# Conditional low-part matmuls for the V and output projections, driven by weight-remainder flags computed on chip, with a new output-weight staging schedule

A Trainium2 kernel in raw Bass, reviewed for correctness before it was run.

## The reference

~~~python
import numpy as np
import jax
import jax.numpy as jnp
def _softmax(x, axis=-1):
    return jax.nn.softmax(x, axis=axis)
def _gelu(x):
    return jax.nn.gelu(x, approximate=True)
def _silu(x):
    return jax.nn.silu(x)
def _sigmoid(x):
    return jax.nn.sigmoid(x)
def _layernorm(x, axis=-1, eps=1e-05):
    m = jnp.mean(x, axis=axis, keepdims=True)
    v = jnp.var(x, axis=axis, keepdims=True)
    return (x - m) / jnp.sqrt(v + eps)
def _scatter_add(tgt, idx, src, axis=0):
    return tgt.at[idx].add(src)
def _segment_sum(src, seg, n):
    return jax.ops.segment_sum(src, seg, n)
kernel_name = 'mk_decoder_postln_d1_seqx_r4_2cb7d6'
def setup_inputs(seed: int=0):
    np.random.seed(seed)
    _w = jnp.asarray
    def _rec_inputs():
        import jax
        import jax.numpy as jnp
        _rk = jax.random.key(seed)
        x = -0.000125 + 0.9999 * jax.random.normal(jax.random.fold_in(_rk, 1), (2, 512, 512), jnp.float32)
        _lenS = 512 - jax.random.randint(jax.random.fold_in(_rk, 7), (2,), 0, max(1, 512 // 4) + 1, jnp.int32)
        _lenS2 = 1024 - jax.random.randint(jax.random.fold_in(_rk, 8), (2,), 0, max(1, 1024 // 4) + 1, jnp.int32)
        _ctx_2048P = jax.random.normal(jax.random.fold_in(_rk, 11), (2, 16, 512), jnp.float32)
        _ctx_2048c = jax.random.dirichlet(jax.random.fold_in(_rk, 511), 0.3 * jnp.ones((16,), jnp.float32), (2, 1024))
        _ctx_2048t = jnp.einsum('bsk,bkd->bsd', _ctx_2048c, _ctx_2048P)
        _ctx_2048t = _ctx_2048t * jax.lax.rsqrt(jnp.mean(jnp.square(_ctx_2048t)) + 1e-12) * 0.953939
        ctx_2048 = 0.00139358 + 0.999369 * (_ctx_2048t + 0.3 * jax.random.normal(jax.random.fold_in(_rk, 611), (2, 1024, 512), jnp.float32))
        return (x, ctx_2048)
    x, ctx_2048 = _rec_inputs()
    def _L0_attn_setup():
        import jax, jax.numpy as jnp
        import numpy as np
        BLOCK = 32
        NUM_HEADS = 16
        HEAD_DIM = 128
        FP4_GRID = jnp.array([0.0, 0.5, 1.0, 1.5, 2.0, 3.0, 4.0, 6.0], dtype=jnp.float32)
        def quantize_to_mxfp4(w, block_size=BLOCK):
            D, F = w.shape
            blocks = w.reshape(D // block_size, block_size, F)
            amax = jnp.max(jnp.abs(blocks), axis=1)
            e = jnp.floor(jnp.log2(jnp.maximum(amax, 1e-12) / 6.0))
            scale = jnp.exp2(e)
            v = blocks / scale[:, None, :]
            idx = jnp.argmin(jnp.abs(jnp.abs(v)[..., None] - FP4_GRID), axis=-1)
            codes = jnp.sign(v) * FP4_GRID[idx]
            return (codes.reshape(D, F).astype(jnp.float32), scale.astype(jnp.float32))
        def _mxfp4_matmul(x, codes, scales, block_size=BLOCK):
            w = codes * jnp.repeat(scales, block_size, axis=0)
            return x @ w
        key = jax.random.key(seed)
        ks = jax.random.split(key, 9)
        B, S, D = (2, 512, 512)
        feat = NUM_HEADS * HEAD_DIM
        x = jax.random.normal(ks[0], (B, S, D), dtype=jnp.float32)
        def make_w(k, din, dout):
            w = jax.random.normal(k, (din, dout), dtype=jnp.float32) * (1.0 / np.sqrt(din))
            return quantize_to_mxfp4(w, BLOCK)
        wq_codes, wq_scales = make_w(ks[1], D, feat)
        wk_codes, wk_scales = make_w(ks[2], D, feat)
        wv_codes, wv_scales = make_w(ks[3], D, feat)
        wo_codes, wo_scales = make_w(ks[4], feat, D)
        bq = jnp.zeros((feat,), jnp.float32)
        bk = jnp.zeros((feat,), jnp.float32)
        bv = jnp.zeros((feat,), jnp.float32)
        bo = jnp.zeros((D,), jnp.float32)
        return {'x': x, 'wq_codes': wq_codes, 'wq_scales': wq_scales, 'bq': bq, 'wk_codes': wk_codes, 'wk_scales': wk_scales, 'bk': bk, 'wv_codes': wv_codes, 'wv_scales': wv_scales, 'bv': bv, 'wo_codes': wo_codes, 'wo_scales': wo_scales, 'bo': bo}
    _L0_attn_all = _L0_attn_setup()
    _L0_attn_in = {k: v for k, v in _L0_attn_all.items() if k in ('wq_codes', 'wq_scales', 'bq', 'wk_codes', 'wk_scales', 'bk', 'wv_codes', 'wv_scales', 'bv', 'wo_codes', 'wo_scales', 'bo')}
    del _L0_attn_all
    def _L0_xattn_setup():
        import jax, jax.numpy as jnp
        import numpy as np
        key = jax.random.key(seed)
        k = jax.random.split(key, 6)
        B, S, D, NKV = (4, 1024, 512, 64)
        inv = D ** (-0.5)
        return {'x': jax.random.normal(k[0], (B, S, D), jnp.float32), 'W_qkv': jax.random.normal(k[1], (3 * D, D), jnp.float32) * inv, 'W_o': jax.random.normal(k[2], (D, D), jnp.float32) * inv, 'beta_q': jnp.array(1.0, jnp.float32), 'beta_k': jnp.array(1.0, jnp.float32), 'gate': jnp.array(0.0, jnp.float32), 'log_tau': jnp.array(0.0, jnp.float32), 'K_mem': jax.random.normal(k[3], (B, NKV, D), jnp.float32), 'V_mem': jax.random.normal(k[4], (B, NKV, D), jnp.float32), 'clip_k': 54}
    _L0_xattn_all = _L0_xattn_setup()
    _L0_xattn_in = {k: v for k, v in _L0_xattn_all.items() if k in ('W_qkv', 'W_o', 'beta_q', 'beta_k', 'gate', 'log_tau')}
    del _L0_xattn_all
    def _L0_ffn_setup():
        import jax, jax.numpy as jnp
        import numpy as np
        HIDDEN = 512
        INTER = 2048
        BATCH, LOCAL_SEQ = (2, 1024)
        key = jax.random.key(seed)
        k1, k2, k3 = jax.random.split(key, 3)
        h_shard = jax.random.normal(k1, (BATCH, LOCAL_SEQ, HIDDEN), dtype=jnp.float32)
        w_gate_up = jax.random.normal(k2, (2 * INTER, HIDDEN), dtype=jnp.float32) * 0.02
        w_down = jax.random.normal(k3, (HIDDEN, INTER), dtype=jnp.float32) * 0.02
        return {'h_shard': h_shard, 'w_gate_up': w_gate_up, 'w_down': w_down}
    _L0_ffn_all = _L0_ffn_setup()
    _L0_ffn_in = {k: v for k, v in _L0_ffn_all.items() if k in ('w_gate_up', 'w_down')}
    del _L0_ffn_all
    return {'x': x, 'ctx_2048': ctx_2048, 'L0_attn_wq_codes': _L0_attn_in['wq_codes'], 'L0_attn_wq_scales': _L0_attn_in['wq_scales'], 'L0_attn_bq': _L0_attn_in['bq'], 'L0_attn_wk_codes': _L0_attn_in['wk_codes'], 'L0_attn_wk_scales': _L0_attn_in['wk_scales'], 'L0_attn_bk': _L0_attn_in['bk'], 'L0_attn_wv_codes': _L0_attn_in['wv_codes'], 'L0_attn_wv_scales': _L0_attn_in['wv_scales'], 'L0_attn_bv': _L0_attn_in['bv'], 'L0_attn_wo_codes': _L0_attn_in['wo_codes'], 'L0_attn_wo_scales': _L0_attn_in['wo_scales'], 'L0_attn_bo': _L0_attn_in['bo'], 'L0_xattn_W_qkv': _L0_xattn_in['W_qkv'], 'L0_xattn_W_o': _L0_xattn_in['W_o'], 'L0_xattn_beta_q': _L0_xattn_in['beta_q'], 'L0_xattn_beta_k': _L0_xattn_in['beta_k'], 'L0_xattn_gate': _L0_xattn_in['gate'], 'L0_xattn_log_tau': _L0_xattn_in['log_tau'], 'L0_ffn_w_gate_up': _L0_ffn_in['w_gate_up'], 'L0_ffn_w_down': _L0_ffn_in['w_down']}
def reference(x, ctx_2048, L0_attn_wq_codes, L0_attn_wq_scales, L0_attn_bq, L0_attn_wk_codes, L0_attn_wk_scales, L0_attn_bk, L0_attn_wv_codes, L0_attn_wv_scales, L0_attn_bv, L0_attn_wo_codes, L0_attn_wo_scales, L0_attn_bo, L0_xattn_W_qkv, L0_xattn_W_o, L0_xattn_beta_q, L0_xattn_beta_k, L0_xattn_gate, L0_xattn_log_tau, L0_ffn_w_gate_up, L0_ffn_w_down):
    import jax
    import jax.numpy as jnp
    def _L0_attn_ref(x, wq_codes, wq_scales, bq, wk_codes, wk_scales, bk, wv_codes, wv_scales, bv, wo_codes, wo_scales, bo):
        import jax, jax.numpy as jnp
        import numpy as np
        BLOCK = 32
        NUM_HEADS = 16
        HEAD_DIM = 128
        FP4_GRID = jnp.array([0.0, 0.5, 1.0, 1.5, 2.0, 3.0, 4.0, 6.0], dtype=jnp.float32)
        def quantize_to_mxfp4(w, block_size=BLOCK):
            D, F = w.shape
            blocks = w.reshape(D // block_size, block_size, F)
            amax = jnp.max(jnp.abs(blocks), axis=1)
            e = jnp.floor(jnp.log2(jnp.maximum(amax, 1e-12) / 6.0))
            scale = jnp.exp2(e)
            v = blocks / scale[:, None, :]
            idx = jnp.argmin(jnp.abs(jnp.abs(v)[..., None] - FP4_GRID), axis=-1)
            codes = jnp.sign(v) * FP4_GRID[idx]
            return (codes.reshape(D, F).astype(jnp.float32), scale.astype(jnp.float32))
        def _mxfp4_matmul(x, codes, scales, block_size=BLOCK):
            w = codes * jnp.repeat(scales, block_size, axis=0)
            return x @ w
        B, S, D = x.shape
        q = _mxfp4_matmul(x, wq_codes, wq_scales) + bq
        k = _mxfp4_matmul(x, wk_codes, wk_scales) + bk
        v = _mxfp4_matmul(x, wv_codes, wv_scales) + bv
        q = q.reshape(B, S, NUM_HEADS, HEAD_DIM)
        k = k.reshape(B, S, NUM_HEADS, HEAD_DIM)
        v = v.reshape(B, S, NUM_HEADS, HEAD_DIM)
        scores = jnp.einsum('bqhd,bkhd->bhqk', q, k) / jnp.sqrt(jnp.float32(HEAD_DIM))
        attn = jax.nn.softmax(scores, axis=-1)
        out = jnp.einsum('bhqk,bkhd->bqhd', attn, v).reshape(B, S, NUM_HEADS * HEAD_DIM)
        return _mxfp4_matmul(out, wo_codes, wo_scales) + bo
    def _L0_xattn_ref(x, W_qkv, W_o, beta_q, beta_k, gate, log_tau, K_mem, V_mem, clip_k):
        import jax, jax.numpy as jnp
        import numpy as np
        D = x.shape[-1]
        scale = D ** (-0.5)
        qkv = x @ W_qkv.T
        Q = qkv[..., :D]
        alpha = jax.nn.sigmoid(gate)
        tau = jnp.exp(log_tau)
        coef = (alpha * beta_q + (1.0 - alpha) * beta_k) * scale * tau
        scores = coef * jnp.einsum('bsd,bnd->bsn', Q, K_mem)
        scores = scores - jnp.max(scores, axis=-1, keepdims=True)
        thr = jax.lax.top_k(scores, clip_k)[0][..., -1:]
        scores = jnp.where(scores < thr, -jnp.inf, scores)
        att = jax.nn.softmax(scores, axis=-1)
        out = jnp.einsum('bsn,bnd->bsd', att, V_mem)
        return out @ W_o.T
    def _L0_ffn_ref(h_shard, w_gate_up, w_down):
        import jax, jax.numpy as jnp
        import numpy as np
        HIDDEN = 512
        INTER = 2048
        BATCH, LOCAL_SEQ = (2, 1024)
        batch, local_seq, hidden = h_shard.shape
        gate_up = jnp.einsum('bsh,oh->bso', h_shard, w_gate_up)
        gate, up = jnp.split(gate_up, 2, axis=-1)
        h = jax.nn.silu(gate) * up
        out = jnp.einsum('bsi,hi->bsh', h, w_down)
        return out
    x = _layernorm(x + _L0_attn_ref(x, L0_attn_wq_codes, L0_attn_wq_scales, L0_attn_bq, L0_attn_wk_codes, L0_attn_wk_scales, L0_attn_bk, L0_attn_wv_codes, L0_attn_wv_scales, L0_attn_bv, L0_attn_wo_codes, L0_attn_wo_scales, L0_attn_bo), axis=-1)
    x = _layernorm(x + _L0_xattn_ref(x, L0_xattn_W_qkv, L0_xattn_W_o, L0_xattn_beta_q, L0_xattn_beta_k, L0_xattn_gate, L0_xattn_log_tau, ctx_2048, ctx_2048, 54), axis=-1)
    x = _layernorm(x + _L0_ffn_ref(x, L0_ffn_w_gate_up, L0_ffn_w_down), axis=-1)
    return x
_drawn_inputs = setup_inputs
def setup_inputs(seed=0):
    import zlib
    import numpy as np
    out = dict(_drawn_inputs(seed))
    spreads = {'L0_attn_bq': (0.0, 0.8),
     'L0_attn_bk': (0.0, 0.8),
     'L0_attn_bv': (0.0, 0.1),
     'L0_attn_bo': (0.0, 0.1)}
    factors = {'L0_attn_wq_scales': 2.869, 'L0_attn_wk_scales': 2.863}
    for name, (base, spread) in spreads.items():
        noise = np.random.default_rng([zlib.crc32(name.encode()), seed]).standard_normal(out[name].shape)
        drawn = base * np.exp(spread * noise) if base else spread * noise
        out[name] = jnp.asarray(drawn.astype(out[name].dtype))
    for name, factor in factors.items():
        out[name] = (out[name] * factor).astype(out[name].dtype)
    return out
~~~

## The kernel before

This version passed the check below.

Parts that the change does not touch are left out, as marked.

~~~python
from contextlib import ExitStack
import concourse.bass as bass
from concourse import mybir
F32 = mybir.dt.float32
F32R = mybir.dt.float32r
BF16 = mybir.dt.bfloat16
ALU = mybir.AluOpType
ACT = mybir.ActivationFunctionType
AX = mybir.AxisListType.X
NB, S, D = 2, 512, 512
NH, HD = 16, 128
SC = float(HD) ** -0.5
NK = 1024
TOPK = 54
NM = 16
EPS = 1e-5
class Queue:
    def __init__(self, sem):
        self.sem = sem
        self.items = []
        self.n = 0
    def add(self, fn, waits, inc):
        if inc:
            self.n += 1
        self.items.append((waits, fn, inc))
        return (self.sem, self.n)
    def emit(self, eng):
        reached = {}
        for waits, fn, inc in self.items:
            for sem, v in waits:
                if reached.get(id(sem), 0) < v:
                    reached[id(sem)] = v
                    eng.wait_ge(sem, v)
            if fn is None:
                continue
            ins = fn(eng)
            if inc:
                ins.then_inc(self.sem, 1)
def flat(ws):
    out = []
    for w in ws:
        if w is None:
            continue
        if isinstance(w, list):
            out += flat(w)
        else:
            out.append(w)
    return out
def decoder_layer(nc, xT, xn, wq, sq, wk, sk, wv, sv, wo, so, bqk, bv, bo,
                  xwq, xwo, ctxT, ctxn, scal, wg, wu, wd, out):
    with ExitStack() as top:
        def sem(name):
            return top.enter_context(nc.semaphore(name))
        pe, act, dve, pool = (Queue(sem(n)) for n in ("s_pe", "s_act", "s_dve", "s_pool"))
        sp = Queue(None)
        def op(q, fn, *waits):
            return q.add(fn, flat(waits), True)
        class Slot:
            def __init__(self, name):
                self.sem = sem(name)
                self.n = 0
            def load(self, dst, src, *waits):
                self.n += 1
                s = self.sem
                sp.add(lambda e: e.dma_start(dst, src).then_inc(s, 16), flat(waits), False)
                return (s, 16 * self.n)
        def mm(outp, pairs, *waits, start=True, stop=True, at={}):
            ws = flat(waits)
            k = len(pairs)
            for i, (a, b) in enumerate(pairs):
                st, sp_ = start and i == 0, stop and i == k - 1
                last = i == k - 1
                def f(e, a=a, b=b, st=st, sp_=sp_):
                    return e.matmul(outp, a, b, start=st, stop=sp_)
                tok = pe.add(f, (ws if i == 0 else []) + flat(at.get(i, [])), last)
            return tok
        def three(ah, al, bh, bl):
            return [(al, bh), (ah, bh), (ah, bl)]
        P = [top.enter_context(nc.psum_tensor(f"p{i}", [128, 512], F32)) for i in range(8)]
        def sbt(ctx, name, shape, dt=F32):
            return ctx.enter_context(nc.sbuf_tensor(name, shape, dt))
        acc = sbt(top, "acc", [128, 8, 512])
        ident = sbt(top, "ident", [128, 128])
        bqk_t = sbt(top, "bqk_t", [128, 32])
        bv_t = sbt(top, "bv_t", [128, 16])
        nms = sbt(top, "nms", [128, 4])
        rs = sbt(top, "rs", [128, 4])
        ri = sbt(top, "ri", [128, 4])
        dm = sbt(top, "dm", [128, 1])
        eps_t = sbt(top, "eps_t", [128, 1])
        sc_t = sbt(top, "sc_t", [128, 4])
        cf = sbt(top, "cf", [128, 8])
        st6 = sbt(top, "st6", [128, 8, 6])
        mv = sbt(top, "mv", [128, 8, 2])
        sd = sbt(top, "sd", [128, 8])
        rstd = sbt(top, "rstd", [128, 8])
        m8 = sbt(top, "m8", [128, 2, 8])
        nmx = sbt(top, "nmx", [128, 8])
        rsx = sbt(top, "rsx", [128, 8])
        rix = sbt(top, "rix", [128, 8])
        t_id0 = op(pool, lambda e: e.memset(ident[:, :], 0.0))
        t_id = op(pool, lambda e: e.affine_select(
            out=ident[:, :], in_=ident[:, :], compare_op=ALU.not_equal, fill=1.0, base=0,
            pattern=[[-1, 128]], channel_multiplier=1), t_id0)
        t_eps = op(pool, lambda e: e.memset(eps_t[:, :], EPS))
        R1 = sbt(top, "R1", [128, 3 * 4096], F32R)
        WV = sbt(top, "WV", [128, 2, 4, 512], F32R)
        V = sbt(top, "V", [128, 2, 2, 4, 512], F32R)
        XT = R1[:, 0:8192].rearrange("p (b x k c) -> p b x k c", b=2, x=2, k=4)
        WQK = R1[:, 8192:12288].rearrange("p (s w x k c) -> p s w x k c", s=2, w=2, x=2, k=4)
        RAW = sbt(top, "RAW", [128, 4, 512])
        SCL = sbt(top, "SCL", [128, 4, 512])
        SX0 = sbt(top, "SX0", [128, 1024])
        ph1 = ExitStack()
        QK = sbt(ph1, "QK", [128, 2, 2, 2, 512], F32R)
        PT = sbt(ph1, "PT", [128, 2, 4, 512], F32R)
        OT = sbt(ph1, "OT", [128, 4, 2, 512], F32R)
        WO = sbt(ph1, "WO", [128, 2, 2, 2, 512], F32R)
        PR = sbt(ph1, "PR", [128, 3, 512])
        BO = sbt(ph1, "BO", [128, 512])
        JK = sbt(ph1, "JK", [128, 2, 512], BF16)
        ph1.close()
        ph2 = ExitStack()
        C1 = sbt(ph2, "C1", [128, 8192], F32R)
        SX = sbt(ph2, "SX", [128, 7, 1024])
        SG = sbt(ph2, "SG", [128, 2, 512])
        CN = sbt(ph2, "CN", [128, 2, 2, 512], F32R)
        ph2.close()
        raw_s = [Slot(f"s_raw{i}") for i in range(4)]
        scl_s = [Slot(f"s_scl{i}") for i in range(4)]
        misc_s = Slot("s_misc")
        acc_s = [Slot(f"s_acc{b}") for b in range(2)]
        x_s = [Slot(f"s_x{i}") for i in range(8)]
        bo_s = Slot("s_bo")
        raw_free = [None] * 4
        npiece = [0]
        W = {}
        pend = []
        NJ = 32
        HB = [(2 * p + i, b) for p in range(6) for b in range(2) for i in range(2)]
        HB += [(12 + i, b) for b in range(2) for i in range(4)]
        WJ = []
        for j, (h, b) in enumerate(HB):
            WJ.append(WJ[j - 2] if j >= 2 and HB[j - 2][0] == h else j)
        AVEND = {(h // 4, b): j for j, (h, b) in enumerate(HB)}
        def piece_a(key, hi, lo, src, ssrc, sview, free, em, el):
            n = npiece[0]
            npiece[0] += 1
            k = n % 4
            td = raw_s[k].load(RAW[:, k, :], src, raw_free[k])
            ts = scl_s[k].load(SCL[:, k, 0:sview], ssrc, raw_free[k])
            raw = RAW[:, k, :]
            if sview == 128:
                rv = raw.rearrange("p (a c) -> p a c", a=4)
                sv_ = SCL[:, k, 0:128].unsqueeze(1).to_broadcast((128, 4, 128))
            else:
                rv, sv_ = raw, SCL[:, k, :]
            tm = op(em, lambda e: e.tensor_tensor(rv, rv, sv_, ALU.mult), td, ts)
            th = op(act, lambda e: e.activation(hi, raw, ACT.Copy), tm, free)
            def b():
                tl = op(el, lambda e: e.tensor_tensor(lo, raw, hi, ALU.subtract), th, free)
                raw_free[k] = tl
                W.setdefault(key, []).extend([th, tl])
            pend.append(b)
        def flush():
            while pend:
                pend.pop(0)()
        def prep_qk(j, w, em=None, el=None):
            h, s = HB[j][0], j % 2
            src, ss = ((wq, sq), (wk, sk))[w]
            hi = WQK[:, s, w, 0].rearrange("p a c -> p (a c)")
            lo = WQK[:, s, w, 1].rearrange("p a c -> p (a c)")
            piece_a(("qk", j, w), hi, lo, src[h], bc8(ss, h), 128, T.get(("proj", j - 2, w)),
                    em or pool, el or pool)
        def bc8(ss, h):
            return ss[:, h * 128:(h + 1) * 128].unsqueeze(1).to_broadcast((16, 8, 128))
        def prep_v(g, kt, em=None, el=None):
            ssrc = sv[:, g * 512:(g + 1) * 512].unsqueeze(1).to_broadcast((16, 8, 512))
            piece_a(("v", g), WV[:, 0, kt], WV[:, 1, kt], wv[g, kt], ssrc, 512,
                    T.get(("vproj", g - 1, 1)), em or pool, el or dve)
        def prep_o(h):
            s, i = (h // 2) % 2, h % 2
            ssrc = so[4 * h:4 * h + 4, :].unsqueeze(1).to_broadcast((4, 32, 512))
            piece_a(("o", h // 2), WO[:, s, i, 0], WO[:, s, i, 1], wo[h], ssrc, 512,
                    T.get(("woproj", h // 2 - 2, 1)), pool, pool)
        T = {}
        bank = [None] * 8
        nf = [0]
        def fbank():
            k = nf[0] % 3
            nf[0] += 1
            return k, P[5 + k][:, :]
        evac = []
        def proj_qk(j, w):
            b, s = HB[j][1], j % 2
            k, ps = fbank()
            pairs = []
            for kt in range(4):
                pairs += three(WQK[:, s, w, 0, kt], WQK[:, s, w, 1, kt], XT[:, b, 0, kt], XT[:, b, 1, kt])
            xt = T[("xt", b)]
            t = mm(ps, pairs, W[("qk", WJ[j], w)], bank[5 + k], at={3 * a: xt[2 * a:2 * a + 2] for a in range(4)})
            evac_qk(j, w, k, ps, t)
        def proj_first():
            (kq, pq), (kk, pk) = fbank(), fbank()
            for kt in range(4):
                xt = T[("xt", 0)][2 * kt:2 * kt + 2]
                tk = []
                for w, ps in ((0, pq), (1, pk)):
                    tk.append(mm(ps, three(WQK[:, 0, w, 0, kt], WQK[:, 0, w, 1, kt], XT[:, 0, 0, kt], XT[:, 0, 1, kt]),
                                 W[("qk", 0, w)], xt, start=kt == 0, stop=kt == 3))
            evac_qk(0, 0, kq, pq, tk[0])
            evac_qk(0, 1, kk, pk, tk[1])
        def evac_qk(j, w, k, ps, t):
            h, s = HB[j][0], j % 2
            T[("proj", j, w)] = t
            bias = bqk_t[:, w * 16 + h:w * 16 + h + 1]
            hi, lo = QK[:, s, w, 0], QK[:, s, w, 1]
            free = T.get(("S", 4 * (j - 2) + 3))
            th = op(act, lambda e: e.activation(hi, ps, ACT.Identity, bias=bias), t, free, T_BIAS)
            def lo_():
                tl = op(dve, lambda e: e.scalar_tensor_tensor(
                    out=lo, in0=ps, scalar=bias, in1=hi, op0=ALU.add, op1=ALU.subtract), th, free, T_BIAS)
                bank[5 + k] = [th, tl]
                T[("qk", j, w)] = [th, tl]
            evac.append(lo_)
        def proj_v(G, b, tt):
            k, ps = fbank()
            pairs = []
            for kt in range(4):
                c = slice(tt * 128, (tt + 1) * 128)
                pairs += three(XT[:, b, 0, kt, c], XT[:, b, 1, kt, c], WV[:, 0, kt], WV[:, 1, kt])
            wv_ = W[("v", G)]
            t = mm(ps, pairs, T[("xt", b)], bank[5 + k], at={3 * a: wv_[2 * a:2 * a + 2] for a in range(4)})
            if tt == 3:
                T[("vproj", G, b)] = t
            hi, lo = V[:, b, 0, tt], V[:, b, 1, tt]
            free = T[("AV", AVEND[G - 1, b])] if G else None
            th = op(act, lambda e: e.activation(hi, ps, ACT.Copy), t, free)
            def lo_():
                tl = op(dve, lambda e: e.tensor_tensor(lo, ps, hi, ALU.subtract), th, free)
                bank[5 + k] = [th, tl]
                T.setdefault(("v", G, b), []).extend([th, tl])
            evac.append(lo_)
        def proj_o(q, tt):
            k, ps = fbank()
            h, b = HB[2 * q]
            p = h // 2
            pairs = []
            for i in range(2):
                j = 2 * q + i
                c = slice(tt * 128, (tt + 1) * 128)
                pairs += three(OT[:, j % 4, 0, c], OT[:, j % 4, 1, c], WO[:, p % 2, i, 0], WO[:, p % 2, i, 1])
            t = mm(ps, pairs, W[("o", p)], T[("ot", 2 * q)], T[("ot", 2 * q + 1)], bank[5 + k])
            if tt == 3:
                T[("woproj", p, b)] = T[("otfree", q)] = t
            a = acc[:, b * 4 + tt]
            def add_():
                r = b * 4 + tt
                ta = op(dve, lambda e: e.tensor_tensor(a, ps, a, ALU.add), t, T[("acc", r)])
                bank[5 + k] = ta
                T[("acc", r)] = ta
            evac.append(add_)
        def scores(i):
            j, qt = divmod(i, 4)
            s = j % 2
            c = slice(qt * 128, (qt + 1) * 128)
            ps = P[i % 2][:, :]
            T[("S", i)] = mm(ps, three(QK[:, s, 0, 0, c], QK[:, s, 0, 1, c], QK[:, s, 1, 0], QK[:, s, 1, 1]),
                             T[("qk", j, 0)], T[("qk", j, 1)], T.get(("exp", i - 2)))
            m = nms[:, i % 4:i % 4 + 1]
            tm = op(dve, lambda e: e.tensor_scalar(JK[:, i % 2, :], ps, -SC, None, ALU.mult, ALU.min, accum_out=m),
                    T[("S", i)], T.get(("max", i - 2)), T.get(("exp", i - 4)))
            T[("max", i)] = tm
        def softexp(i):
            ps = P[i % 2][:, :]
            m = nms[:, i % 4:i % 4 + 1]
            T[("exp", i)] = op(act, lambda e: e.activation(
                PR[:, i % 3, :], ps, ACT.Exp, bias=m, scale=SC, accum_out=rs[:, i % 4:i % 4 + 1]),
                T[("max", i)], T.get(("T", i - 3)), T.get(("rec", i - 4)))
        def recip(i):
            T[("rec", i)] = op(dve, lambda e: e.reciprocal(ri[:, i % 4:i % 4 + 1], rs[:, i % 4:i % 4 + 1]),
                               T[("exp", i)], T.get(("norm", i - 4)))
        def norm(i):
            p = PR[:, i % 3, :]
            T[("norm", i)] = op(dve, lambda e: e.tensor_scalar(p, p, ri[:, i % 4:i % 4 + 1], None, ALU.mult),
                                T[("rec", i)])
        def transp(i):
            j, qt = divmod(i, 4)
            tp = P[2 + i % 2][:, :]
            free = T.get(("Tev", i - 2))
            for kt in range(4):
                c = slice(kt * 128, (kt + 1) * 128)
                t = pe.add(lambda e, c=c: e.transpose(tp[:, c], PR[:, i % 3, c], ident[:, :]),
                           flat([T[("norm", i)], free, t_id]) if kt == 0 else [], kt == 3)
            T[("T", i)] = t
            c = slice(qt * 128, (qt + 1) * 128)
            tv = tp.rearrange("p (a c) -> p a c", a=4)
            hi, lo = PT[:, 0, :, c], PT[:, 1, :, c]
            fr = T.get(("AV", j - 1))
            th = op(act, lambda e: e.activation(hi, tv, ACT.Copy), t, fr)
            def lo_():
                tl = op(dve, lambda e: e.tensor_tensor(lo, tv, hi, ALU.subtract), th, fr)
                T[("Tev", i)] = [th, tl]
            evac.append(lo_)
        def av(j):
            h, b = HB[j]
            G, hh = h // 4, h % 4
            c = slice(hh * 128, (hh + 1) * 128)
            pairs = []
            for kt in range(4):
                pairs += three(V[:, b, 0, kt, c], V[:, b, 1, kt, c], PT[:, 0, kt], PT[:, 1, kt])
            ps = P[4][:, :]
            t = mm(ps, pairs, T[("v", G, b)], [T[("Tev", 4 * j + q)] for q in range(4)], T.get(("ot", j - 1)))
            T[("AV", j)] = t
            bias = bv_t[:, h:h + 1]
            hi, lo = OT[:, j % 4, 0], OT[:, j % 4, 1]
            fr = T.get(("otfree", j // 2 - 2))
            th = op(act, lambda e: e.activation(hi, ps, ACT.Identity, bias=bias), t, fr, T_BIAS)
            def lo_():
                tl = op(dve, lambda e: e.scalar_tensor_tensor(
                    out=lo, in0=ps, scalar=bias, in1=hi, op0=ALU.add, op1=ALU.subtract), th, fr, T_BIAS)
                T[("ot", j)] = [th, tl]
            evac.append(lo_)
        def evacs():
            while evac:
                evac.pop(0)()
        t_x = {}
        def load_x(b, kt):
            t_x[b, kt] = x_s[4 * b + kt].load(acc[:, 4 * b + kt], xT[b][:, kt * 512:(kt + 1) * 512])
        def split_x(b, kt):
            raw, hi, lo = acc[:, 4 * b + kt], XT[:, b, 0, kt], XT[:, b, 1, kt]
            td = t_x[b, kt]
            th = op(act, lambda e: e.activation(hi, raw, ACT.Copy), td)
            tl = op(dve, lambda e: e.tensor_tensor(lo, raw, hi, ALU.subtract), th)
            T.setdefault(("xt", b), []).extend([th, tl])
        def load_acc(b):
            t_acc[b] = acc_s[b].load(acc[:, 4 * b:4 * b + 4, :], xn[:, 4 * b:4 * b + 4, :], T[("xt", b)])
        t_acc = [None, None]
        def ln_stats(rows):
            ts = [op(dve, lambda e, r=r: e.bn_stats(st6[:, r, :], acc[:, r]), T[("acc", r)]) for r in rows]
            for r, t in zip(rows, ts):
                T[("mv", r)] = op(dve, lambda e, r=r: e.bn_aggr(mv[:, r, :], st6[:, r, :]), t)
        def ln_rstd(r0, n):
            t = op(act, lambda e: e.activation(sd[:, r0:r0 + n], mv[:, r0:r0 + n, 1], ACT.Sqrt, bias=eps_t[:, 0:1]),
                   [T[("mv", r)] for r in range(r0, r0 + n)], t_eps)
            t = op(dve, lambda e: e.reciprocal(rstd[:, r0:r0 + n], sd[:, r0:r0 + n]), t)
            for r in range(r0, r0 + n):
                T[("rstd", r)] = t
        def ln_apply(r):
            a = acc[:, r]
            T[("acc", r)] = op(dve, lambda e: e.tensor_scalar(
                a, a, mv[:, r, 0:1], rstd[:, r:r + 1], ALU.subtract, ALU.mult), T[("rstd", r)])
        def act_table(f):
            op(act, lambda e: e.activation(dm[:, 0:1], eps_t[:, 0:1], f), t_eps, T.get(("dm",)))
            T[("dm",)] = (act.sem, act.n)
        stage = {"n": 0, "free": [None, None]}
        def staged(ps, hi, lo, t, free, four=False):
            s = stage["n"] % 2
            stage["n"] += 1
            buf = SG[:, s, :]
            if four:
                buf = buf.rearrange("p (a c) -> p a c", a=4)
            tc = op(act, lambda e: e.activation(buf, ps, ACT.Copy), t, stage["free"][s], free, T[("otfree", 15)])
            th = op(act, lambda e: e.activation(hi, ps, ACT.Copy), t, free)
            tl = op(pool, lambda e: e.tensor_tensor(lo, buf, hi, ALU.subtract), tc, th, free)
            stage["free"][s] = tl
            return [tc, th], [th, tl]
        def direct(ps, hi, lo, t, free):
            th = op(act, lambda e: e.activation(hi, ps, ACT.Copy), t, free)
            tl = op(dve, lambda e: e.tensor_tensor(lo, ps, hi, ALU.subtract), th, free)
            return [th, tl], [th, tl]
        def to_T(r, dst, k, into, evac_, free=None):
            tp = P[k][:, :]
            for kt in range(4):
                c = slice(kt * 128, (kt + 1) * 128)
                t = pe.add(lambda e, c=c: e.transpose(tp[:, c], acc[:, r, c], ident[:, :]),
                           flat([T[("acc", r)], bank[k], t_id]) if kt == 0 else [], kt == 3)
            c = slice((r % 4) * 128, (r % 4 + 1) * 128)
            tv = tp.rearrange("p (a c) -> p a c", a=4)
            hi, lo = dst[:, 0, :, c], dst[:, 1, :, c]
            if evac_ == "staged":
                bank[k], done = staged(tv, hi, lo, t, free, True)
            else:
                bank[k], done = direct(tv, hi, lo, t, free)
            T.setdefault(into, []).extend(done)
        def conv(hi, lo, src, free):
            k = npiece[0] % 4
            npiece[0] += 1
            td = raw_s[k].load(RAW[:, k, :], src, raw_free[k])
            raw = RAW[:, k, :]
            th = op(act, lambda e: e.activation(hi, raw, ACT.Copy), td, free)
# ... lines 392 to 394 left out
        XW = WV
        QX = V
        X2T = R1[:, 0:4096].rearrange("p (x k c) -> p x k c", x=2, k=4)
        OX = X2T
        CT0 = R1[:, 4096:12288].rearrange("p (k x c) -> p k x c", k=4, x=2)
        PX = R1[:, 4096:12288].rearrange("p (x k c) -> p x k c", x=2, k=8)
        CT1 = C1[:, :].rearrange("p (k x c) -> p k x c", k=4, x=2)
        CT = (CT0, CT1)
        WD = C1[:, 0:3072].rearrange("p (s x c) -> p s x c", s=3, x=2)
        HH = C1[:, 3072:5120].rearrange("p (s x c) -> p s x c", s=2, x=2)
        CN2 = C1[:, 5120:8192].rearrange("p (s x c) -> p s x c", s=3, x=2)
        WF = V[:, 0].rearrange("p x k c -> p (x k c)").rearrange("p (s x c) -> p s x c", s=4, x=2)
        X3 = (V[:, 1], R1[:, 4096:8192].rearrange("p (x k c) -> p x k c", x=2, k=4))
        HF = SX0[:, :].rearrange("p (s c) -> p s c", s=2)
        SCLW = SCL[:, :, :].rearrange("p (s a) c -> p s (a c)", s=2)
        WX = (SCLW[:, 0, :], SX[:, 0, :])
# ... lines 411 to 535 left out
        def w_o(b, tt, k):
# ... lines 537 to 543 left out
            t = mm(ps, pairs, T[("xw", 1)], bank[k],
                   at={3 * m: T[("ox", b, m, 0 if b else half * 256)] for m in range(4)})
            a = acc[:, r]
            bank[k] = T[("acc", r)] = op(dve, lambda e: e.scalar_tensor_tensor(
                out=a, in0=ps, scalar=rix[:, r:r + 1], in1=a, op0=ALU.mult, op1=ALU.add), t, T[("acc", r)], T[("rix", r)])
        def ln2(b, half, steps=0):
            r = 4 * b + 2 * half
# ... lines 551 to 557 left out
        def load_gu(n):
            if n < 2 * NM:
                m, s = n % NM, n % 2
                free = T[("gu", n - 2)] if n > 1 else T[("xsl", 0)]
                T[("wf", n)] = [conv(WF[:, 2 * s + i, 0], WF[:, 2 * s + i, 1], src, free)
                                for i, src in enumerate((wg[m], wu[m]))]
        def load_wd(n):
            if n < 2 * NM:
                free = T[("down", n - 3)] if n > 2 else T[("xsl", 1)]
                T[("wd", n)] = conv(WD[:, n % 3, 0], WD[:, n % 3, 1], wd[n % NM], free)
        def gu(n, banks, halves=(0, 1)):
            b, s = n // NM, n % 2
            c = slice(halves[0] * 256, halves[-1] * 256 + 256)
            for i in range(2):
                k = banks[i]
                pairs = []
                for kt in range(4):
                    d = slice(kt * 128, (kt + 1) * 128)
                    pairs += three(WF[:, 2 * s + i, 0, d], WF[:, 2 * s + i, 1, d], X3[b][:, 0, kt, c], X3[b][:, 1, kt, c])
                T[("g", n, i)] = mm(P[k][:, c], pairs, T[("wf", n)][i], [T[("x3", b, h)] for h in halves],
                                    bank[k] if halves[0] == 0 else None)
            T[("gu", n)] = T[("g", n, 1)]
        def act_gu(n, banks):
            s = n % 2
            kg, ku = banks
            g, u = P[kg][:, :], P[ku][:, :]
            hf, hi, lo = HF[:, s, :], HH[:, s, 0, :], HH[:, s, 1, :]
            fr = [T.get(("down", n - 2)), T[("xsl", 1)]]
            t = op(act, lambda e: e.activation(hf, g, ACT.Silu), T[("g", n, 0)], T.get(("hl", n - 2)), T[("TX", 1)])
            bank[kg] = t
            t = op(dve, lambda e: e.tensor_tensor(hf, u, hf, ALU.mult), T[("g", n, 1)], t)
            bank[ku] = t
            a = op(act, lambda e: e.activation(hi, hf, ACT.Copy), t, fr)
            T[("hl", n)] = [a, op(dve, lambda e: e.tensor_tensor(lo, hf, hi, ALU.subtract), a, fr)]
        def down(n):
            m, s = n % NM, n % 2
            for tt in range(4):
                c = slice(tt * 128, (tt + 1) * 128)
                t = mm(P[tt][:, :], three(HH[:, s, 0, c], HH[:, s, 1, c], WD[:, n % 3, 0], WD[:, n % 3, 1]),
                       T[("hl", n)], T[("wd", n)], bank[tt] if m == 0 else None, start=m == 0, stop=m == NM - 1)
                T[("dn", tt)] = t
            T[("down", n)] = t
        out_s = Slot("s_out")
        def ffn_end(b):
            act_table(ACT.Sqrt)
            for tt in range(4):
                r = 4 * b + tt
                a, ps = acc[:, r], P[tt][:, :]
                bank[tt] = T[("acc", r)] = op(dve, lambda e, a=a, ps=ps: e.tensor_tensor(a, ps, a, ALU.add),
                                              T[("dn", tt)], T[("acc", r)])
            ln_stats(range(4 * b, 4 * b + 4))
            ln_rstd(4 * b, 4)
            for r in range(4 * b, 4 * b + 4):
                ln_apply(r)
                T[("out",)] = out_s.load(out[r], acc[:, r], T[("acc", r)])
        prep_qk(0, 0, dve, dve)
        load_x(0, 0)
# ... lines 615 to 618 left out
        for kt in range(4):
            split_x(0, kt)
        t_b = misc_s.load(bqk_t[:, :], bqk)
        t_b = misc_s.load(bv_t[:, :], bv)
        T_BIAS = misc_s.load(sc_t[:, :], scal)
        prep_v(0, 0, pool, dve)
        prep_v(0, 1, pool, dve)
        proj_first()
        evacs()
# ... lines 628 to 631 left out
        flush()
        prep_v(0, 2, pool, dve)
        prep_v(0, 3, dve, dve)
        flush()
# ... lines 636 to 644 left out
        flush()
        t_bo = bo_s.load(BO[:, :], bo.to_broadcast((128, 512)))
        def add_bo(r):
            T[("acc", r)] = T[("bo",)] = op(pool, lambda e: e.tensor_tensor(acc[:, r], acc[:, r], BO[:, :], ALU.add),
                                            t_acc[r // 4], t_bo)
        g_, lt, bq_, bk_ = (sc_t[:, i:i + 1] for i in range(4))
        t = op(act, lambda e: e.activation(cf[:, 0:1], g_, ACT.Exp, scale=-1.0), T_BIAS)
        t2 = op(act, lambda e: e.activation(cf[:, 1:2], lt, ACT.Exp))
        t = op(dve, lambda e: e.tensor_scalar(cf[:, 2:3], cf[:, 0:1], 1.0, None, ALU.add), t)
        t = op(dve, lambda e: e.reciprocal(cf[:, 3:4], cf[:, 2:3]), t)
        ta = op(dve, lambda e: e.tensor_scalar(cf[:, 4:5], cf[:, 3:4], -1.0, 1.0, ALU.mult, ALU.add), t)
        tb = op(dve, lambda e: e.tensor_scalar(cf[:, 5:6], cf[:, 3:4], bq_, None, ALU.mult), t)
        t = op(dve, lambda e: e.scalar_tensor_tensor(out=cf[:, 6:7], in0=cf[:, 4:5], scalar=bk_,
                                                     in1=cf[:, 5:6], op0=ALU.mult, op1=ALU.add), ta, tb)
        T_CF = op(dve, lambda e: e.tensor_scalar(cf[:, 7:8], cf[:, 6:7], cf[:, 1:2], float(D) ** -0.5,
                                                 ALU.mult, ALU.mult), t, t2)
        for i in range(4 * NJ):
            j, qt = divmod(i, 4)
            if i + 1 < 4 * NJ:
                recip(i + 1)
            if qt < 2 and j + 1 < NJ:
                proj_qk(j + 1, qt)
            if i + 1 < 4 * NJ:
                norm(i + 1)
            if qt == 3:
                transp(i)
            if qt == 0 and j > 0:
                av(j - 1)
            if qt >= 2 and j >= 2:
                proj_o(j // 2 - 1, 2 * (j % 2) + qt - 2)
            if qt >= 2:
                u = j % 8
                if u < 2 and j >= 8:
                    proj_v(j // 8, 1, 2 * u + qt - 2)
                elif 1 <= j <= 2:
                    proj_v(0, 1, 2 * j + qt - 4)
                elif u >= 6 and j < 24:
                    proj_v(j // 8 + 1, 0, 2 * (u - 6) + qt - 2)
            if qt < 3:
                transp(i)
            if i + 2 < 4 * NJ:
                scores(i + 2)
            evacs()
            if i + 2 < 4 * NJ:
                softexp(i + 2)
            todo = []
            if j % 8 in (4, 5) and qt < 2 and j < 24:
                todo.append(lambda: prep_v(j // 8 + 1, 2 * (j % 8 - 4) + qt))
            if qt < 2 and j + 2 < NJ and WJ[j + 2] == j + 2:
                todo.append(lambda: prep_qk(j + 2, qt))
            if qt == 2 and (j % 4 < 2 if j < 24 else j < 28):
                todo.append(lambda: prep_o(2 * (j // 4) + j % 2 if j < 24 else j - 12))
            if not todo:
                flush()
            for f in todo:
                f()
                while len(pend) > 1:
                    pend.pop(0)()
            if j == 0 and qt < 2:
                split_x(1, 2 * qt)
                split_x(1, 2 * qt + 1)
            if j == 0 and qt == 3:
                load_acc(0)
                load_acc(1)
            if j in (1, 3):
                add_bo(2 * (j - 1) + qt)
            if j in (28, 29) and qt >= 2:
                load_xw(0, 2 * (j - 28) + qt - 2, T[("vproj", 3, 1)])
            if (j, qt) == (29, 0):
                ln_stats([0, 1])
# ... lines 715 to 717 left out
            if (j, qt) == (30, 0):
                for r in range(4):
                    ln_apply(r)
            if j == 30 and qt in (1, 2):
                for r in (2 * qt - 2, 2 * qt - 1):
                    k, _ = fbank()
                    to_T(r, X2T, 5 + k, ("x2t", 0, r // 2), "direct")
            if 122 <= i <= 124:
                for n in range(3 * (i - 122), min(3 * (i - 121), 8)):
                    load_ct(0, n, T[("proj", 31, 1)])
            if i in (123, 124):
                for m in (2 * (i - 123), 2 * (i - 123) + 1):
                    k, _ = fbank()
                    q_proj(0, m, 5 + k)
            if i == 125:
                T_SCL = list(raw_free)
            if i in (125, 126):
                for hf in range(2):
                    k, _ = fbank()
                    xs(i - 125, hf, 5 + k)
                run(i - 124)
# ... lines 739 to 743 left out
        flush()
        T[("TE", 127)] = [T[("Tev", 127)], T[("exp", 127)], T[("norm", 127)]]
        bank[0:2] = [T[("exp", 126)], T[("exp", 127)]]
        bank[2:4] = [T[("Tev", 126)], T[("Tev", 127)]]
        ALL, LEFT, RIGHT = slice(0, 512), slice(0, 256), slice(256, 512)
        xs(2, 0, 0)
# ... lines 750 to 753 left out
        evacs()
        bank[4] = T[("ot", NJ - 1)]
        for n in range(4, 8):
            load_ct(1, n, T[("AV", 31)])
# ... lines 758 to 812 left out
        for kt in range(8):
# ... lines 814 to 816 left out
            if kt < 7:
                run(2 if kt < 2 else 1)
        ox(0, range(4), range(4), LEFT)
        load_cn()
# ... lines 821 to 887 left out
        for n in range(2, 2 * NM + 1):
            if n in before:
                before[n]()
            if n < 2 * NM:
                banks = (4, 5) if n % 2 or 6 <= n < NM else (6, 7)
                gu(n, banks)
                act_gu(n, banks)
                load_gu(n + 2)
            if n < 7:
                load_cn()
            if n in after:
                after[n]()
            run(5)
            down(n - 1)
            load_wd(n + 2)
            if n % NM == 0:
                ffn_end(n // NM - 1)
        sp.add(None, [T[("out",)]], False)
        block = top.enter_context(nc.Block())
        @block.sync
        def _(e):
            sp.emit(e)
        @block.tensor
        def _(e):
            pe.emit(e)
        @block.vector
        def _(e):
            dve.emit(e)
        @block.scalar
        def _(e):
            act.emit(e)
        @block.gpsimd
        def _(e):
            pool.emit(e)
def kernel(**inputs):
    import numpy as np
    import concourse.bacc as bacc
    from concourse import mybir as mb
    from concourse.bass_utils import run_bass_kernel_spmd
    a = {k: np.asarray(v) for k, v in inputs.items()}
    def qk(w):
        return w.reshape(16, 4, 8, 16, 128).transpose(3, 0, 2, 1, 4).reshape(16, 128, 512)
    def rows(w):
        return w.reshape(4, 128, -1).transpose(1, 0, 2)
    x, ctx = a["x"], a["ctx_2048"]
    gu = a["L0_ffn_w_gate_up"]
    def inner(w):
        return w.reshape(16, 128, 4, 128).transpose(0, 3, 2, 1).reshape(16, 128, 512)
    arrays = {
        "xT": x.reshape(2, 512, 16, 4, 8).transpose(0, 2, 4, 3, 1).reshape(2, 128, 2048),
        "xn": x.reshape(8, 128, 512).transpose(1, 0, 2),
        "wq": qk(a["L0_attn_wq_codes"]), "sq": a["L0_attn_wq_scales"],
        "wk": qk(a["L0_attn_wk_codes"]), "sk": a["L0_attn_wk_scales"],
        "wv": a["L0_attn_wv_codes"].reshape(16, 4, 8, 4, 512).transpose(3, 1, 0, 2, 4).reshape(4, 4, 128, 512),
        "sv": a["L0_attn_wv_scales"],
# ... lines 943 to 952 left out
    }
    nc = bacc.Bacc("TRN2", target_bir_lowering=False, num_devices=1)
    sent, args = {}, {}
    for name, v in arrays.items():
        v = np.ascontiguousarray(v)
        sent["in_" + name] = v
        args[name] = nc.dram_tensor("in_" + name, v.shape, mb.dt.from_np(v.dtype), kind="ExternalInput").ap()
    args["out"] = nc.dram_tensor("out_x", (8, 128, 512), mb.dt.float32, kind="ExternalOutput").ap()
    decoder_layer(nc, **args)
    r = run_bass_kernel_spmd(nc, [sent], core_ids=[0])
    return r.results[0]["out_x"].reshape(2, 512, 512)
~~~

## The change

The V and output weights are MXFP4 codes times power-of-two scales, so their float32r high part should be exact and the low part zero. The change sums the absolute low parts on the scalar engine, folds them across partitions with a ones matmul, and loads the result into a tensor-engine register. The high-by-low products of `proj_o`, and of `proj_v` except where `G == b == 0`, then run only if the flag is non-zero, which saves about a third of those matmuls. Output weights are staged a head pair at a time, so each flag is ready before its first use.

~~~diff
--- before.py
+++ after.py
@@ -3,8 +3,9 @@
 from concourse import mybir
 F32 = mybir.dt.float32
 F32R = mybir.dt.float32r
 BF16 = mybir.dt.bfloat16
+I32 = mybir.dt.int32
 ALU = mybir.AluOpType
 ACT = mybir.ActivationFunctionType
 AX = mybir.AxisListType.X
 NB, S, D = 2, 512, 512
@@ -63,18 +64,30 @@
                 self.n += 1
                 s = self.sem
                 sp.add(lambda e: e.dma_start(dst, src).then_inc(s, 16), flat(waits), False)
                 return (s, 16 * self.n)
-        def mm(outp, pairs, *waits, start=True, stop=True, at={}):
+        def mm(outp, pairs, *waits, start=True, stop=True, count=True, at={}):
             ws = flat(waits)
             k = len(pairs)
             for i, (a, b) in enumerate(pairs):
                 st, sp_ = start and i == 0, stop and i == k - 1
-                last = i == k - 1
+                last = count and i == k - 1
                 def f(e, a=a, b=b, st=st, sp_=sp_):
                     return e.matmul(outp, a, b, start=st, stop=sp_)
                 tok = pe.add(f, (ws if i == 0 else []) + flat(at.get(i, [])), last)
             return tok
+        regs = {}
+        def mm_if(outp, pairs, extra, reg, flag, t_flag, *waits, at={}):
+            pe.add(lambda e: e.load(regs[reg], flag), flat([t_flag]), False) if t_flag else None
+            mm(outp, pairs[:-1], *waits, stop=False, count=False, at=at)
+            def f(e):
+                with e.If_ne(regs[reg], 0):
+                    for a, b in extra:
+                        e.matmul(outp, a, b, start=False, stop=False)
+            pe.add(f, [], False)
+            return mm(outp, pairs[-1:], at.get(len(pairs) - 1), start=False)
+        def two(ah, al, bh):
+            return [(al, bh), (ah, bh)]
         def three(ah, al, bh, bl):
             return [(al, bh), (ah, bh), (ah, bl)]
         P = [top.enter_context(nc.psum_tensor(f"p{i}", [128, 512], F32)) for i in range(8)]
         def sbt(ctx, name, shape, dt=F32):
@@ -95,14 +108,20 @@
         sd = sbt(top, "sd", [128, 8])
         rstd = sbt(top, "rstd", [128, 8])
         m8 = sbt(top, "m8", [128, 2, 8])
         nmx = sbt(top, "nmx", [128, 8])
+        ones = sbt(top, "ones", [128, 1])
+        mag = sbt(top, "mag", [128, 48])
+        fsum = sbt(top, "fsum", [1, 12, 4])
+        flag = sbt(top, "flag", [1, 12])
+        JA = sbt(top, "JA", [128, 512], BF16)
         rsx = sbt(top, "rsx", [128, 8])
         rix = sbt(top, "rix", [128, 8])
         t_id0 = op(pool, lambda e: e.memset(ident[:, :], 0.0))
         t_id = op(pool, lambda e: e.affine_select(
             out=ident[:, :], in_=ident[:, :], compare_op=ALU.not_equal, fill=1.0, base=0,
             pattern=[[-1, 128]], channel_multiplier=1), t_id0)
+        t_one = op(pool, lambda e: e.memset(ones[:, :], 1.0))
         t_eps = op(pool, lambda e: e.memset(eps_t[:, :], EPS))
         R1 = sbt(top, "R1", [128, 3 * 4096], F32R)
         WV = sbt(top, "WV", [128, 2, 4, 512], F32R)
         V = sbt(top, "V", [128, 2, 2, 4, 512], F32R)
@@ -117,9 +136,9 @@
         OT = sbt(ph1, "OT", [128, 4, 2, 512], F32R)
         WO = sbt(ph1, "WO", [128, 2, 2, 2, 512], F32R)
         PR = sbt(ph1, "PR", [128, 3, 512])
         BO = sbt(ph1, "BO", [128, 512])
-        JK = sbt(ph1, "JK", [128, 2, 512], BF16)
+        JK = sbt(ph1, "JK", [128, 512], BF16)
         ph1.close()
         ph2 = ExitStack()
         C1 = sbt(ph2, "C1", [128, 8192], F32R)
         SX = sbt(ph2, "SX", [128, 7, 1024])
@@ -142,8 +161,35 @@
         WJ = []
         for j, (h, b) in enumerate(HB):
             WJ.append(WJ[j - 2] if j >= 2 and HB[j - 2][0] == h else j)
         AVEND = {(h // 4, b): j for j, (h, b) in enumerate(HB)}
+        now = [0]
+        checks, sums = [], []
+        FL = {}
+        def check_lo(key, lo, tl):
+            checks.append((now[0], key, lo, tl))
+        def run_checks(every=False):
+            while checks and (every or checks[0][0] < now[0]):
+                _, key, lo, tl = checks.pop(0)
+                first, n, col, ts = FL.setdefault(key, (4 * len(FL), 4 if key[0] == "v" else 2, len(FL), []))
+                m = mag[:, first + len(ts):first + len(ts) + 1]
+                ts.append(op(act, lambda e: e.activation(JA[:, :], lo, ACT.Abs, accum_out=m), tl))
+                if len(ts) == n:
+                    sums.append((now[0], key))
+        def run_sums():
+            while sums and sums[0][0] < now[0]:
+                _, key = sums.pop(0)
+                first, n, col, ts = FL[key]
+                k, ps = fbank()
+                o = ps[0:1, 0:n]
+                t = pe.add(lambda e: e.matmul(o, ones[:, 0:1], mag[:, first:first + n], start=True, stop=True),
+                           flat([ts, t_one, bank[5 + k]]), True)
+                t = op(act, lambda e: e.activation(fsum[:, col, 0:n], o, ACT.Copy, accum_out=flag[:, col:col + 1]), t)
+                bank[5 + k] = t
+                T[("flag", *key)] = t
+        def flag_of(key):
+            c = FL[key][2]
+            return flag[0:1, c:c + 1].bitcast(I32), T[("flag", *key)]
         def piece_a(key, hi, lo, src, ssrc, sview, free, em, el):
             n = npiece[0]
             npiece[0] += 1
             k = n % 4
@@ -160,8 +206,10 @@
             def b():
                 tl = op(el, lambda e: e.tensor_tensor(lo, raw, hi, ALU.subtract), th, free)
                 raw_free[k] = tl
                 W.setdefault(key, []).extend([th, tl])
+                if key[0] != "qk":
+                    check_lo(key, lo, tl)
             pend.append(b)
         def flush():
             while pend:
                 pend.pop(0)()
@@ -224,14 +272,21 @@
                 T[("qk", j, w)] = [th, tl]
             evac.append(lo_)
         def proj_v(G, b, tt):
             k, ps = fbank()
-            pairs = []
+            pairs, extra = [], []
             for kt in range(4):
                 c = slice(tt * 128, (tt + 1) * 128)
-                pairs += three(XT[:, b, 0, kt, c], XT[:, b, 1, kt, c], WV[:, 0, kt], WV[:, 1, kt])
+                xh, xl = XT[:, b, 0, kt, c], XT[:, b, 1, kt, c]
+                pairs += two(xh, xl, WV[:, 0, kt])
+                extra.append((xh, WV[:, 1, kt]))
             wv_ = W[("v", G)]
-            t = mm(ps, pairs, T[("xt", b)], bank[5 + k], at={3 * a: wv_[2 * a:2 * a + 2] for a in range(4)})
+            if G == b == 0:
+                t = mm(ps, pairs + extra, T[("xt", b)], bank[5 + k],
+                       at={**{2 * a: [wv_[2 * a]] for a in range(4)}, **{8 + a: [wv_[2 * a + 1]] for a in range(4)}})
+            else:
+                f, t_f = flag_of(("v", G))
+                t = mm_if(ps, pairs, extra, "v", f, None if tt else t_f, T[("xt", b)], wv_, bank[5 + k])
             if tt == 3:
                 T[("vproj", G, b)] = t
             hi, lo = V[:, b, 0, tt], V[:, b, 1, tt]
             free = T[("AV", AVEND[G - 1, b])] if G else None
@@ -244,14 +299,17 @@
         def proj_o(q, tt):
             k, ps = fbank()
             h, b = HB[2 * q]
             p = h // 2
-            pairs = []
+            pairs, extra = [], []
             for i in range(2):
                 j = 2 * q + i
                 c = slice(tt * 128, (tt + 1) * 128)
-                pairs += three(OT[:, j % 4, 0, c], OT[:, j % 4, 1, c], WO[:, p % 2, i, 0], WO[:, p % 2, i, 1])
-            t = mm(ps, pairs, W[("o", p)], T[("ot", 2 * q)], T[("ot", 2 * q + 1)], bank[5 + k])
+                pairs += two(OT[:, j % 4, 0, c], OT[:, j % 4, 1, c], WO[:, p % 2, i, 0])
+                extra.append((OT[:, j % 4, 0, c], WO[:, p % 2, i, 1]))
+            f, t_f = flag_of(("o", p))
+            t = mm_if(ps, pairs, extra, "o", f, None if tt else t_f, W[("o", p)], T[("ot", 2 * q)], T[("ot", 2 * q + 1)],
+                      bank[5 + k])
             if tt == 3:
                 T[("woproj", p, b)] = T[("otfree", q)] = t
             a = acc[:, b * 4 + tt]
             def add_():
@@ -267,10 +325,10 @@
             ps = P[i % 2][:, :]
             T[("S", i)] = mm(ps, three(QK[:, s, 0, 0, c], QK[:, s, 0, 1, c], QK[:, s, 1, 0], QK[:, s, 1, 1]),
                              T[("qk", j, 0)], T[("qk", j, 1)], T.get(("exp", i - 2)))
             m = nms[:, i % 4:i % 4 + 1]
-            tm = op(dve, lambda e: e.tensor_scalar(JK[:, i % 2, :], ps, -SC, None, ALU.mult, ALU.min, accum_out=m),
-                    T[("S", i)], T.get(("max", i - 2)), T.get(("exp", i - 4)))
+            tm = op(dve, lambda e: e.tensor_scalar(JK[:, :], ps, -SC, None, ALU.mult, ALU.min, accum_out=m),
+                    T[("S", i)], T.get(("max", i - 1)), T.get(("exp", i - 4)))
             T[("max", i)] = tm
         def softexp(i):
             ps = P[i % 2][:, :]
             m = nms[:, i % 4:i % 4 + 1]
@@ -659,8 +717,9 @@
         T_CF = op(dve, lambda e: e.tensor_scalar(cf[:, 7:8], cf[:, 6:7], cf[:, 1:2], float(D) ** -0.5,
                                                  ALU.mult, ALU.mult), t, t2)
         for i in range(4 * NJ):
             j, qt = divmod(i, 4)
+            now[0] = i
             if i + 1 < 4 * NJ:
                 recip(i + 1)
             if qt < 2 and j + 1 < NJ:
                 proj_qk(j + 1, qt)
@@ -683,18 +742,20 @@
             if qt < 3:
                 transp(i)
             if i + 2 < 4 * NJ:
                 scores(i + 2)
+            run_sums()
             evacs()
             if i + 2 < 4 * NJ:
                 softexp(i + 2)
+            run_checks()
             todo = []
             if j % 8 in (4, 5) and qt < 2 and j < 24:
                 todo.append(lambda: prep_v(j // 8 + 1, 2 * (j % 8 - 4) + qt))
             if qt < 2 and j + 2 < NJ and WJ[j + 2] == j + 2:
                 todo.append(lambda: prep_qk(j + 2, qt))
-            if qt == 2 and (j % 4 < 2 if j < 24 else j < 28):
-                todo.append(lambda: prep_o(2 * (j // 4) + j % 2 if j < 24 else j - 12))
+            if qt >= 2 and (j % 4 == 0 and j < 28 or j == 26):
+                todo.append(lambda: prep_o((j // 2 if j < 24 else j - 12) + qt - 2))
             if not todo:
                 flush()
             for f in todo:
                 f()
@@ -908,8 +969,9 @@
         def _(e):
             sp.emit(e)
         @block.tensor
         def _(e):
+            regs.update((n, e.alloc_register("lo_" + n)) for n in ("v", "o"))
             pe.emit(e)
         @block.vector
         def _(e):
             dve.emit(e)
~~~

## The check

The check is the build for the chip, then a run in the instruction-level simulator with its race detector on. The run must end, and the outputs must be finite and agree with the reference within bounds. The ways it can end:

A. it passes
B. a data race: two accesses to the same memory (SBUF, PSUM or DRAM) that nothing orders, a PSUM bank conflict among them
C. a semaphore race: a wait that different increments can meet, or an increment or clear that is not ordered with a wait and can change what the wait sees
D. deadlock or hang: instructions wait on each other for ever, whether the build finds the cycle, the simulator stops, or the run times out
E. NaN or inf turns up in an output or on the way
F. wrong values: finite, but they differ from the reference by more than the check allows
G. a read of memory that was never written or still holds another tile's data, or an access out of bounds
H. the build refuses the kernel: no space, an operand or instruction that the hardware rules do not allow, or a check of the builder such as low-precision accumulation
I. the chip stops the program with an error

## The review, before the run

**Deferred closures in `run_checks` (least trusted).** `Queue.add` only stores `fn`; `emit` calls it inside the Block, after all the Python has run. `run_checks` builds `lambda e: e.activation(JA[:, :], lo, ACT.Abs, accum_out=m)` inside a `while`, and binds neither `lo` nor `m` as defaults. Every lambda from one call therefore sees the last `lo` and `m`. Elsewhere the code guards against this with `c=c`, `r=r` and `a=a, ps=ps`.

The question is whether one call ever handles two checks.
- The four ("v", 0) pieces are flushed before the loop, all stamped 0.
- At i=0 the test `checks[0][0] < now[0]` is 0 < 0, so nothing runs.
- At i=1 all four are popped in one call. All four instructions then read `WV[:, 1, 3]` and write `mag[:, 3:4]`.
- `mag[:, 0:3]` is never written by anything.

At i=2 `run_sums` issues `e.matmul(o, ones[:, 0:1], mag[:, first:first + n], ...)` with first=0 and n=4. It reads three unwritten columns, which the simulator holds as NaN. If that read were let through, the NaN would pass into PSUM, `fsum` and `flag`. Read as int32 the flag would then be non-zero, so the branch would be taken and would add products with a zero low part. The final output could then still be right, but the unwritten read remains.

Later keys escape, because at most one piece stays in `pend`. For example, o0 is stamped 3 and o1 is stamped 4, so each is checked in its own call. The v1 pieces land at 17, 18, 21 and 22. `run_sums` has the same closure pattern but never handles two keys in one call.

**`JA`.** The four back-to-back ACT writes at i=1 share `JA`, and by the closure also `mag[:, 3]`, with no self-wait. `JK` and `dm` do carry self-waits. If the detector counts same-engine write-after-write, this is a race that precedes the matmul.

**Other points checked**
- Semaphore counts: `mm(..., count=False)`, the register load and the branch do not increment. Only the final matmul does, so `s_pe` is the same on either path. No waits sit inside the branch.
- Deadlock: every token comes from an operation already queued, so no cycle arises.
- Flag timing: v0 is ready at i=2 and used at i=6; v1 at i=24 against 26; o0 at 6 against 10; o6 at 102 against 106; o7 at 110 against 114.
- Registers: each is reloaded at `tt == 0`; G and q do not interleave.
- `prep_o`: heads 0 to 15 are each staged once. For p=7 at j=26, `woproj(5, 1)` was recorded at j=25, qt=3, so `T.get` finds it.
- Low-part reuse: ACT's read of `WO`/`WV` finishes before the flag. PE waits for the flag before `woproj`/`vproj`, and the next write waits on those.
- PSUM: at most three `fbank` calls precede `evacs()`, as at i=38 (`proj_o`, `proj_v`, sum), on three distinct banks. The sum sets `bank[5 + k]` after ACT's read. Twelve sums leave the three-bank rotation unchanged after the loop.
- Sizes: 4 V keys and 8 O keys fill 12 flags and fit in the 48 `mag` columns.
- SBUF: about 212.7 KB per partition before padding, against the roughly 208 KiB (212,992 B) the Trainium skill's SBUF page calls usable. It is tight, but halving `JK` pays for most of the addition.
- Accumulation: the first matmul alone has `start=True`, and the optional ones add in the same bank.
- Numerics: wv and wo scales stay powers of two, so skipping is exact; a non-zero flag falls back to the full sum.
- `JK` with one slot waits on `("max", i - 1)`, which is sound.
- Register load and `If_ne` on the tensor engine cannot be confirmed from the text.

The unwritten `mag` columns are certain from the code. What is open is whether it is reported as the read, as NaN, or after a `JA` race.

A 0.08, B 0.24, C 0.01, D 0.02, E 0.23, F 0.02, G 0.34, H 0.05, I 0.01

Forecast: G

## The result

The version failed with a data race.

~~~text
RaceCondition: Single-core race (core 0)
WRITE(JA) without proper synchronization with prior op WRITE(JA) which is Activation instruction #31, but this WRITE is only synchronized with Activation instructions through #27.
Prior Instruction I-8914 : ACT Activation out=[dt.bfloat16@JA_set:[[512, 128], [1, 512]], dt.float32@mag_set+3:[[48, 128], [1, 1]]] in=[dt.float32r@WV_set+3584:[[4096, 128], [1, 512]], 0, 1, 0] func=ActivationFunctionType.Abs  update:S[s_act]++1
Current Instruction I-8915 : ACT Activation out=[dt.bfloat16@JA_set:[[512, 128], [1, 512]], dt.float32@mag_set+3:[[48, 128], [1, 1]]] in=[dt.float32r@WV_set+3584:[[4096, 128], [1, 512]], 0, 1, 0] func=ActivationFunctionType.Abs  update:S[s_act]++1
~~~

## The repair

A later version passed the same check. Against the failing version:

~~~diff
--- before.py
+++ after.py
@@ -166,30 +166,34 @@
         checks, sums = [], []
         FL = {}
         def check_lo(key, lo, tl):
             checks.append((now[0], key, lo, tl))
         def run_checks(every=False):
             while checks and (every or checks[0][0] < now[0]):
                 _, key, lo, tl = checks.pop(0)
                 first, n, col, ts = FL.setdefault(key, (4 * len(FL), 4 if key[0] == "v" else 2, len(FL), []))
                 m = mag[:, first + len(ts):first + len(ts) + 1]
-                ts.append(op(act, lambda e: e.activation(JA[:, :], lo, ACT.Abs, accum_out=m), tl))
+                T[("JA",)] = op(act, lambda e, lo=lo, m=m: e.activation(JA[:, :], lo, ACT.Abs, accum_out=m),
+                                tl, T.get(("JA",)))
+                ts.append(T[("JA",)])
                 if len(ts) == n:
                     sums.append((now[0], key))
         def run_sums():
             while sums and sums[0][0] < now[0]:
                 _, key = sums.pop(0)
                 first, n, col, ts = FL[key]
                 k, ps = fbank()
                 o = ps[0:1, 0:n]
-                t = pe.add(lambda e: e.matmul(o, ones[:, 0:1], mag[:, first:first + n], start=True, stop=True),
+                t = pe.add(lambda e, o=o, first=first, n=n: e.matmul(o, ones[:, 0:1], mag[:, first:first + n],
+                                                                  start=True, stop=True),
                            flat([ts, t_one, bank[5 + k]]), True)
-                t = op(act, lambda e: e.activation(fsum[:, col, 0:n], o, ACT.Copy, accum_out=flag[:, col:col + 1]), t)
+                t = op(act, lambda e, o=o, col=col, n=n: e.activation(fsum[:, col, 0:n], o, ACT.Copy,
+                                                                       accum_out=flag[:, col:col + 1]), t)
                 bank[5 + k] = t
                 T[("flag", *key)] = t
         def flag_of(key):
             c = FL[key][2]
             return flag[0:1, c:c + 1].bitcast(I32), T[("flag", *key)]
         def piece_a(key, hi, lo, src, ssrc, sview, free, em, el):
             n = npiece[0]
             npiece[0] += 1
             k = n % 4
~~~

## Which parts matter

Each of these was run through the same check:

- only the part of the repair at lines 175 to 175 (from `ts.append(op(act, lambda e: e.activation(JA[:, :], lo, ACT.Abs, accum_`) of the failing version: passed the check
- only the part of the repair at lines 184 to 186 (from `t = pe.add(lambda e: e.matmul(o, ones[:, 0:1], mag[:, first:first + n]`) of the failing version: failed with a data race, as before

## Why

**The fault.** `run_checks` issues several scalar-engine instructions that all write the one scratch tile `JA`, with nothing between them:

`ts.append(op(act, lambda e: e.activation(JA[:, :], lo, ACT.Abs, accum_out=m), tl))`

The only wait passed is `tl`, the token of the instruction that wrote the low part being checked (on the vector engine for V pieces, on gpsimd for output pieces). No wait names the previous write of `JA`.

**Order of events.** The four ("v", 0) pieces are flushed before the loop, so `check_lo` stamps them all with `now[0]` equal to 0. At i=0 the test `checks[0][0] < now[0]` reads 0 < 0 and fails. At i=1 it holds for all four, and one call adds four Abs instructions in a row to the ACT queue.

The `tl` waits do not separate them. All four tokens are `s_dve` values from before the loop, since these `prep_v` calls pass `dve` as `el`. In the same trip `softexp(3)` runs just before `run_checks()` and waits on `T[("max", 3)]`, a later `s_dve` value. `Queue.emit` skips waits already covered: `if reached.get(id(sem), 0) < v`. The four Abs instructions therefore go out with no wait at all.

The detector reports this. One write of `JA` is Activation instruction #31, and the write after it is ordered only after Activation instructions up to #27. How those numbers count out cannot be checked, because part of the setup is left out. The destination `mag_set+3` does fix the trip: only key ("v", 0) has `first` equal to 0, and its checks all run at i=1.

**A second fault in the same line.** The lambda binds neither `lo` nor `m`, and `emit` calls it after all the Python has run. Both printed instructions read `WV_set+3584`, which is 1·2048 + 3·512, that is `WV[:, 1, 3]`. Both write `mag_set+3`. Two instructions meant for different pieces carry the last piece's operands. As written, `mag[:, 0:3]` is never filled, and the matmul in `run_sums` at i=2 would read those columns. The run stopped at the race, so this second fault was not reported.

**The repair.** The part at line 175 alone passed. It does two things:
- `T.get(("JA",))` makes each Abs wait for the previous one on `s_act`. That value is new each time, so `emit` does issue the wait. This removes the reported race by real ordering.
- `lo=lo, m=m` binds the operands at creation, so each piece is summed into its own `mag` column.

The two were not run apart. Binding alone would leave the `JA` writes unordered, so the race should remain (not run). The wait alone would leave `mag[:, 0:3]` unwritten (not run).

The part at lines 184 to 186 alone failed as before, and line 175 passed without it, so the pass does not need it. Its lambdas are also late-bound. By the flush schedule, however, each `run_sums` call handles at most one key and has its own local scope, so binding changes nothing there. The pass with line 175 alone agrees.

**Not settled.** The detector stopped at its first finding. Whether later Abs instructions, issued one per call in later trips, were also unordered is not shown.

## On a chip

The unordered writes of `JA` should do no harm on a chip, since no shown line reads `JA`. The late-bound operands would leave `mag[:, 0:3]` holding stale bytes, so the ("v", 0) flag would be arbitrary: a false non-zero only adds products of zero low parts, while a false zero would matter only if a low part were non-zero. This rests on the code; no chip run is shown.

## The review in hindsight

The review named the cause and chose another letter. It found the unbound lambda, counted the four checks into i=1, and predicted the operands `WV[:, 1, 3]` and `mag[:, 3:4]` that the message prints. It also named the four back-to-back writes of `JA` "with no self-wait".

What went wrong is the weight given to a sentence that is itself true: "If the detector counts same-engine write-after-write, this is a race that precedes the matmul." The condition was left open, and G was placed above B.

The code gave evidence on it. `JK` is written by the vector engine and read by no shown line, yet in the changed version every write after the first carries a wait on an earlier `max`. The change itself moved that wait from `("max", i - 2)` to `("max", i - 1)` when `JK` went from two slots to one. Such a wait serves only to order writes of a write-only tile on one engine. The review noted that `JK` and `dm` carry self-waits and called the `JK` wait sound, but did not draw that conclusion.

With the condition granted, its own order decides the letter. The `JA` writes are at i=1, and the matmul that reads `mag` is at i=2 and waits on them, so the race comes first.

## What to carry to other kernels

Give a shared junk output on the scalar or vector engine a write-after-write wait or an explicit drain, even when one engine does all the writing and nobody reads it: the race detector objects to two such writes left unordered. Check any wait on another engine's token: it does not supply that order if the queue had passed the value before the earlier write, nor if the token's instruction does not itself come after that write. In code that queues lambdas and calls them later, bind every loop variable as a default, and look for the trip in which one call handles more than one item. When two faults stand in one line, work out which faulty access the run reaches first; here that was the one reported.
